# A change to a kernel

A Trainium2 kernel in Tile for eight cores. Each change is traced through the code before it is run; then its result is given, and at the end why.

## The inputs

From the reference program:

~~~python
kernel_name = 'mk_adaln_attn_ffn_d1_seqx_r4_553b1d'
~~~

The reference program's inputs, by name, type and shape, before any split over the cores:

~~~text
x: bfloat16 [8, 512, 256]
cond_1024: bfloat16 [8, 256]
L0_cond_Wx: bfloat16 [256, 256]
L0_cond_Wh: bfloat16 [256, 256]
L0_cond_b: bfloat16 [256]
L0_attn_A_log: bfloat16 [64]
L0_attn_D: bfloat16 [256]
L0_attn_C_re: bfloat16 [256, 64]
L0_attn_C_im: bfloat16 [256, 64]
L0_attn_log_dt: bfloat16 [256]
L0_cond2_W_f: bfloat16 [256, 256]
L0_cond2_b_f: bfloat16 [256]
L0_cond2_W_i: bfloat16 [256, 256]
L0_cond2_b_i: bfloat16 [256]
L0_cond2_W_h: bfloat16 [256, 256]
L0_cond2_b_h: bfloat16 [256]
L0_ffn_router_w: bfloat16 [256, 16]
L0_ffn_router_b: bfloat16 [16]
L0_ffn_w_gate: bfloat16 [16, 256, 352]
L0_ffn_w_up: bfloat16 [16, 256, 352]
L0_ffn_w_down: bfloat16 [16, 352, 256]
L0_ffn_sw_gate: bfloat16 [256, 352]
L0_ffn_sw_up: bfloat16 [256, 352]
L0_ffn_sw_down: bfloat16 [352, 256]
~~~

## The kernel

This version passes the check below. Parts that the changes do not touch are left out, as marked.

~~~python
import ml_dtypes
import numpy as np
import concourse.bass as bass
import concourse.tile as tile
from concourse import mybir
from concourse.kernels.custom_comms.mesh import tile_mesh_allgather_device
from concourse.replica_groups import get_cc_xor_peer_info
F32, F16, BF = mybir.dt.float32, mybir.dt.float16, mybir.dt.bfloat16
U32, U16, I32 = mybir.dt.uint32, mybir.dt.uint16, mybir.dt.int32
AF = mybir.ActivationFunctionType
OP = mybir.AluOpType
AX = mybir.AxisListType
SYNC = mybir.DependencyInfo(mybir.DependencyClass.Sync, mybir.DependencyReason.DATA)
NOSYNC = mybir.DependencyInfo(mybir.DependencyClass.NoSync, mybir.DependencyReason.SCHED_ONLY)
GROUPS = [list(range(8))]
ALL = ("core_a", "core_b", "hbm")
WARM = 18
NSEG = 64
E = 16
NT = 23
CAP = 640.0
TOL = 2.0 ** -8
NFIX = 16
OOB = 2000.0
def input_shard_spec():
    return {
        "x": (ALL, None, None),
        "cond_1024": (ALL, None),
        "L0_attn_C_re": (ALL, None),
        "L0_attn_log_dt": (ALL,),
    }
def _tables():
    p = np.arange(128)
    base = 8 * (p % 64) + p // 64
    kk = np.arange(512)
    fwd = np.zeros((128, 4, 1024), np.float16)
    for g in range(4):
        t = base + 2 * g
        ang = np.pi * ((t[:, None] * (2 * kk[None, :] + 1)) % 2048) / 1024.0
        fwd[:, g, :512] = np.cos(ang)
        fwd[:, g, 512:] = np.sin(ang)
    l = np.arange(512)
    inv = np.zeros((128, 8, 512), np.float16)
    for q in range(4):
# ... lines 45 to 47 left out
        inv[:, 4 + q, :] = np.sin(ang)
    return fwd, inv, base.astype(np.float32)
def kernel(tc, ins, outs):
    nc = tc.nc
    V, S, P, G, D = nc.vector, nc.scalar, nc.tensor, nc.gpsimd, nc.sync
# ... lines 53 to 69 left out
    mask_d = nc.inline_tensor(np.tile(lower, (1, 128)), name="lowmask")
    xin, out = ins["x"], outs[0]
    pid = nc.sync.partition_id()
    with tc.sbuf_pool(name="sb", bufs=1) as sb, tc.sbuf_pool(name="wk", bufs=2) as wk, \
            tc.psum_pool(name="ps", bufs=1) as ps:
        turns = []
        def pt(tag, shape=(128, 512), dt=F32, name=None):
            if tag == "u":
                tag = "bk"[len(turns) % 2]
                turns.append(tag)
            return ps.tile(list(shape), dt, tag=tag, bufs=2, name=name or "ps_" + tag)
        x_t = sb.tile([128, 4, 256], BF, name="x_t")
        D.dma_start(out=x_t[:], in_=xin[0].rearrange("(i p) d -> p i d", p=128))
        eyeb = sb.tile([128, 128], BF, name="eyeb")
        S.dma_start(out=eyeb[:], in_=eyeb_d[:, :])
        Wx = sb.tile([128, 2, 256], BF, name="Wx")
        D.dma_start(out=Wx[:], in_=ins["L0_cond_Wx"].rearrange("(k p) h -> p k h", p=128))
        Wh = sb.tile([128, 2, 256], BF, name="Wh")
        S.dma_start(out=Wh[:], in_=ins["L0_cond_Wh"].rearrange("(k p) h -> p k h", p=128))
        brow = sb.tile([128, 256], BF, name="brow")
        G.memset(brow[:], 0.0)
        row0 = sb.tile([2, 128], BF, name="row0")
        D.dma_start(out=row0[:], in_=ins["cond_1024"][0].rearrange("(k p) -> k p", p=128))
        G.dma_start(out=brow[0:1, :], in_=ins["L0_cond_b"].rearrange("(o d) -> o d", o=1))
        dtb = sb.tile([128, 16], BF, name="dtb")
        alb = sb.tile([128, 1], BF, name="alb")
        for h in range(2):
            D.dma_start(out=alb[64 * h:64 * h + 64, :], in_=ins["L0_attn_A_log"].rearrange("(n o) -> n o", o=1))
            D.dma_start(out=dtb[64 * h:64 * h + 64, :],
                        in_=ins["L0_attn_log_dt"][16 * h:16 * h + 16].rearrange("(o m) -> o m", o=1).to_broadcast([64, 16]))
        rows = sb.tile([8, 128], BF, name="rows")
        for i, n in enumerate(["L0_attn_D", "L0_cond2_b_f", "L0_cond2_b_i", "L0_cond2_b_h"]):
            G.dma_start(out=rows[2 * i:2 * i + 2, :], in_=ins[n].rearrange("(k p) -> k p", p=128))
        cst = sb.tile([128, 441], F32, name="cst")
        D.dma_start(out=cst[:], in_=cst_d[:, :])
        C16 = sb.tile([16, 2, 64], BF, name="C16")
        G.dma_start(out=C16[:], in_=ins["L0_attn_C_re"].rearrange("(h m) n -> m h n", h=2))
        fwd = sb.tile([128, 4, 1024], F16, name="fwd")
        D.dma_start(out=fwd[:], in_=fwd_d[:, :, :])
        gw_n = {}
        for n in ("W_f", "W_i", "W_h"):
            gw_n[n] = sb.tile([128, 2, 256], BF, name="n" + n)
            D.dma_start(out=gw_n[n][:], in_=ins["L0_cond2_" + n].rearrange("(k p) d -> p k d", p=128))
        inv = sb.tile([128, 8, 512], F16, name="inv", tag="inv")
        D.dma_start(out=inv[:], in_=inv_d[:, :, :])
        lmask = sb.tile([128, 8], F32, name="lmask")
        D.dma_start(out=lmask[:], in_=mask_d[bass.ds(pid, 1), :].rearrange("o (p r) -> (o p) r", p=128))
        rw = sb.tile([128, 2, E], BF, name="rw")
        D.dma_start(out=rw[:], in_=ins["L0_ffn_router_w"].rearrange("(k p) e -> p k e", p=128))
        rbp = sb.tile([128, E], BF, name="rbp")
        G.memset(rbp[:], 0.0)
        D.dma_start(out=rbp[0:1, :], in_=ins["L0_ffn_router_b"].rearrange("(o e) -> o e", o=1))
        wg = sb.tile([128, E + 1, 2, 352], BF, name="wg")
        wu = sb.tile([128, E + 1, 2, 352], BF, name="wu")
        wd = sb.tile([128, E + 1, 3, 256], BF, name="wd")
# ... lines 125 to 127 left out
        D.dma_start(out=wd[:, E, 0:2, :], in_=ins["L0_ffn_sw_down"][0:256].rearrange("(k p) f -> p k f", p=128))
        D.dma_start(out=wd[0:96, E, 2, :], in_=ins["L0_ffn_sw_down"][256:352])
# ... lines 130 to 135 left out
        ones_s = sb.tile([128, 128], BF, name="ones_s")
        V.memset(ones_s[:], 1.0)
        ones4 = sb.tile([128, 256], BF, name="ones4")
        V.memset(ones4[:], 1.0)
        zero = sb.tile([128, 512], F32, name="zero")
        G.memset(zero[:], 0.0)
        rw32 = sb.tile([128, 2, E], F32, name="rw32")
        G.tensor_copy(out=rw32[:], in_=rw[:])
        epsb = sb.tile([128, 1], F32, name="epsb")
        V.memset(epsb[:], 1e-8)
        xP = sb.tile([128, 2, 8, NSEG + 3], BF, name="xP")
# ... lines 147 to 157 left out
        h0v = sb.tile([128, 2], F32, name="h0v")
        vec = sb.tile([128, 8], F32, name="vec")
        Dv, bfv, biv, bhv = (vec[:, 2 * i:2 * i + 2] for i in range(4))
        eyeh = sb.tile([128, 128], F16, name="eyeh")
        V.tensor_copy(out=eyeh[:], in_=eyeb[:])
        hA = [sb.tile([128, 2, 2, 32], F16, name=f"hs{i}") for i in range(2)]
        uT = sb.tile([128, 2, 8, NSEG], F16, name="uT")
        latest = {}
        def seq(engine, inst):
            if engine in latest:
                tc.add_manual_dep(inst.ins, latest[engine].ins.name, NOSYNC, reason="in the order written")
            latest[engine] = inst
            return inst
        def mm(*args, **kw):
            return seq("PE", P.matmul(*args, skip_group_check=True, **kw))
        def turn_pe(*args):
            return seq("PE", P.transpose(*args))
        def act(**kw):
            return seq("ACT", S.activation(**kw))
        u4 = sb.tile([128, 4, 256], F16, name="u4")
        todo = []
        def fft_turn(U, g):
            pu = pt("a", (128, 256), F16, "pu")
            for h in range(2):
                turn_pe(pu[:, 128 * h:128 * h + 128],
                        uT[:, h, 2 * g:2 * g + 2, :].rearrange("p s k -> p (s k)"), eyeh[:])
            V.tensor_copy(out=u4[:, g, :], in_=pu[:])
            todo.extend((U, g, q) for q in (0, 4, 1, 5, 2, 6, 3, 7))
        def fft_queue(n):
            for U, g, q in todo[:n]:
                mm(U[q % 4][:, q // 4, :], lhsT=fwd[:, g, 128 * q:128 * q + 128], rhs=u4[:, g, :],
                   start=(g == 0 and q < 4), stop=(g == 3))
            del todo[:n]
        trib = sb.tile([128, 128], BF, name="trib")
        V.tensor_copy(out=trib[:], in_=cst[:, c_tri:c_tri + 128])
        i128 = sb.tile([128, 128], BF, name="i128")
        V.tensor_copy(out=i128[:], in_=cst[:, c_row:c_row + 128])
        alpha = sb.tile([128, 1], F32, name="alpha")
        dts = sb.tile([128, 16], F32, name="dts")
        nad = sb.tile([128, 16], F32, name="nad")
        arg2 = sb.tile([128, 16, 2, 4], F32, name="arg2")
        E2r = sb.tile([128, 16, 2, 4], F32, name="E2r")
        E2 = sb.tile([128, 16, 2, 2, 4], F16, name="E2")
        V.memset(E2[:], 0.0)
        E1 = sb.tile([128, 16, 2, 64], F16, name="E1", tag="e4")
        Kt = sb.tile([128, 4, 32], F16, name="Kt")
        Kmy = sb.tile([128, 256], F16, name="Kmy")
        Kall = sb.tile([128, 8, 256], F16, name="Kall")
        gwT = {}
        diagD = sb.tile([128, 2, 128], BF, name="diagD")
        def k_scales():
            pv = pt("k", (128, 8), BF, "pv")
            turn_pe(pv[:], rows[:], eyeb[0:8, 0:8])
            V.tensor_copy(out=vec[:], in_=pv[:])
            pc = pt("k", (128, 16), BF, "pc")
            turn_pe(pc[:], C16[:].rearrange("m h n -> m (h n)"), eyeb[0:16, 0:16])
            act(out=alpha[:], in_=alb[:], func=AF.Exp)
            act(out=dts[:], in_=dtb[:], func=AF.Exp)
            V.tensor_scalar(out=nad[:], in0=dts[:], scalar1=alpha[:], scalar2=-1.0, op0=OP.mult, op1=OP.mult)
            V.tensor_tensor(out=arg2[:].rearrange("p m s g -> p m (s g)"), in0=nad[:].unsqueeze(2).to_broadcast([128, 16, 8]),
                            in1=cst[:, c_g2:c_g2 + 8].unsqueeze(1).to_broadcast([128, 16, 8]), op=OP.mult)
            return pc
        def k_phases(pc):
            act(out=E2r[:], in_=arg2[:], func=AF.Exp)
            for h in range(2):
                half = slice(64 * h, 64 * h + 64)
                V.tensor_tensor(out=E2[half, :, h].rearrange("p m s g -> p m (s g)"), in0=E2r[half].rearrange("p m s g -> p m (s g)"),
                                in1=pc[half].unsqueeze(2).to_broadcast([64, 16, 8]), op=OP.mult)
        def k_rates(c):
            arg1 = wk.tile([128, 2, 64], F32, name="arg1", bufs=3)
            V.tensor_tensor(out=arg1[:], in0=nad[:, 2 * c:2 * c + 2].unsqueeze(2).to_broadcast([128, 2, 64]),
                            in1=cst[:, c_base:c_base + 64].unsqueeze(1).to_broadcast([128, 2, 64]), op=OP.mult)
            act(out=E1[:, 2 * c:2 * c + 2, 0, :], in_=arg1[:], func=AF.Exp)
            V.tensor_copy(out=E1[:, 2 * c:2 * c + 2, 1, :], in_=E1[:, 2 * c:2 * c + 2, 0, :])
        kps = {}
        def k_times(part):
            if part == 0:
                kps["pk"] = pt("k", (128, 16, 2, 2, 4), F32, "pk")
            pk = kps["pk"]
            for m in range(4 * part, 4 * part + 4):
                mm(pk[:, m].rearrange("p h s g -> p (h s g)"), lhsT=E1[:, m].rearrange("p s k -> p (s k)"),
                   rhs=E2[:, m].rearrange("p h s g -> p (h s g)"), start=(m == 0), stop=(m == 15))
            if part == 3:
                for s2 in range(2):
                    half = slice(64 * s2, 64 * s2 + 64)
                    for h in range(2):
                        V.tensor_copy(out=Kt[half, :, 16 * h:16 * h + 16].rearrange("p g m -> p m g"), in_=pk[half, :, h, s2, :])
        def k_spectrum(part):
            if part == 0:
                kps["pkf"] = pt("k", (128, 8, 32), F32, "pkf")
            pkf = kps["pkf"]
            for q in (part,):
                for g in range(4):
                    mm(pkf[:, q, :], lhsT=fwd[:, g, 128 * q:128 * q + 128], rhs=Kt[:, g, :],
                       start=(q == 0 and g == 0), stop=(g == 3))
            if part == 7:
                V.tensor_scalar(out=Kmy[:], in0=pkf[:].rearrange("p q m -> p (q m)"), scalar1=1.0 / 512.0, scalar2=None, op0=OP.mult)
                tile_mesh_allgather_device(tc, Kall[:], Kmy[:], "R p f -> S p R f", replica_groups=GROUPS)
        def gate_weights(n):
            gwT[n] = sb.tile([128, 2, 256], BF, name="T" + n)
            pw = pt("a", (128, 2, 256), BF, "pw")
            for k in range(2):
                for h in range(2):
                    turn_pe(pw[:, k, 128 * h:128 * h + 128], gw_n[n][:, h, 128 * k:128 * k + 128], eyeb[:])
            V.tensor_copy(out=gwT[n][:], in_=pw[:])
        xw = [pt("t", (128, 8, 2, 32), F32, f"xw{i}") for i in range(2)]
        def x_part(i, part):
            m, k = part // 3, part % 3
            if k < 2:
                mm(xw[i][:, :, m, :], lhsT=Wx[:, k, 128 * m:128 * m + 128], rhs=xT[:, k, :, 32 * i:32 * i + 32],
                   start=(part == 0), stop=False)
            else:
                mm(xw[i][:, :, m, :], lhsT=brow[:, 128 * m:128 * m + 128], rhs=ones4[:].rearrange("p (s k) -> p s k", k=32),
                   start=False, stop=False)
        between = {2 * j: [] for j in range(WARM + 9)}
        between.update({2 * j + 1: [] for j in range(WARM + 9)})
        def at(j, i, f, *args):
            between[2 * j + i].append(lambda: f(*args))
        def scales():
            kps["pc"] = k_scales()
# ... lines 278 to 288 left out
        U = []
        def start_fft():
            U.extend(pt("u", (128, 2, 256), F32, f"U{i}") for i in range(4))
# ... lines 292 to 300 left out
        def fill(i, j, m):
            if m == 0:
                pr[i, j // 2] = pt("ab"[i], (128, 2, 2, 32), F32, "pr")
            o = pr[i, j // 2][:, :, m, :]
            c = 3 + (j - WARM) // 8 + 32 * i
            s = (j - WARM) % 8
            for k in range(2):
                mm(o, lhsT=Wx[:, k, 128 * m:128 * m + 128], rhs=xP[:, k, s:s + 2, c:c + 32], start=(m == 0 and k == 0), stop=False)
            mm(o, lhsT=brow[:, 128 * m:128 * m + 128], rhs=ones_s[:, 0:64].rearrange("p (s k) -> p s k", s=2), start=False, stop=False)
        guess = sb.tile([128, 2, NSEG], F16, name="guess")
# ... lines 311 to 315 left out
        for j in range(WARM + 8):
# ... lines 317 to 321 left out
            for i in range(2):
                c0 = a if i == 0 else 0
                pre = pr[i, j // 2][:, j % 2] if j < WARM else xw[i][:, d]
                if prev is not None:
                    for k in range(2):
                        for m in range(2):
                            mm(pre[:, m, c0:], lhsT=Wh[:, k, 128 * m:128 * m + 128], rhs=prev[:, i, k, c0:],
                               start=False, stop=(k == 1))
                act(out=nxt[:, i, :, c0:], in_=pre[:, :, c0:], func=AF.Tanh)
                if j >= WARM:
                    V.tensor_copy(out=uT[:, :, d, 32 * i:32 * i + 32], in_=nxt[:, i])
                if j // 2 * 2 + 2 < WARM:
                    fill(i, j // 2 * 2 + 2, j % 2)
                if i == 1 and j == 0:
# ... lines 336 to 338 left out
                    for t in hA:
                        V.tensor_copy(out=t[:, 0, :, 0:3], in_=h0v[:].unsqueeze(2).to_broadcast([128, 2, 3]))
                for f in between[2 * j + i]:
                    f()
# ... lines 343 to 346 left out
        for h in range(2):
            V.tensor_scalar(out=diagD[:, h, :], in0=eyeb[:], scalar1=Dv[:, h:h + 1], scalar2=None, op0=OP.mult)
        gap = sb.tile([128, 2, NSEG - 1], F32, name="gap")
        G.tensor_tensor(out=gap[:], in0=guess[:, :, 1:NSEG], in1=uT[:, :, 7, 0:NSEG - 1], op=OP.subtract)
        G.tensor_tensor(out=gap[:], in0=gap[:], in1=gap[:], op=OP.mult)
        worst = sb.tile([128, 1], F32, name="worst")
        V.reduce_max(out=worst[:], in_=gap[:].rearrange("p m k -> p (m k)"), axis=AX.X)
        bad = sb.tile([128, 1], BF, name="bad")
        V.tensor_scalar(out=bad[:], in0=worst[:], scalar1=TOL * TOL, scalar2=None, op0=OP.is_gt)
        pbad = pt("t", (1, 1), F32, "pbad")
        P.matmul(pbad[:], lhsT=bad[:], rhs=ones_s[:, 0:1], start=True, stop=True)
        nbad = sb.tile([1, 1], I32, name="nbad")
        V.tensor_copy(out=nbad[:], in_=pbad[:])
        apart = nc.values_load(nbad[:], min_val=0, max_val=128,
                               skip_runtime_bounds_check_because="a count of at most 128 partitions")
        Us = sb.tile([128, 4, 2, 256], F16, name="Us", tag="e4")
        Y = sb.tile([128, 2, 4, 256], F16, name="Y")
        x1 = sb.tile([128, 2, 512], F16, name="x1")
        dummy = sb.tile([1, 4], F32, name="dummy")
        def conv(U, preload):
            if preload:
                S.activation(out=dummy[:, 0:1], in_=uT[0:1, 0, 7, 63:64], func=AF.Sigmoid)
            x1p = [pt("a", (128, 512), F32, "x1p") for h in range(2)]
            for h in range(2):
                P.matmul(x1p[h][:], lhsT=eyeb[:], rhs=xT[:, h].rearrange("p s k -> p k s"), start=True, stop=False)
                P.matmul(x1p[h][:], lhsT=diagD[:, h, :], rhs=uT[:, h].rearrange("p s k -> p k s"), start=False, stop=False)
            for i in range(4):
                S.activation(out=Us[:, i], in_=U[i][:], func=AF.Copy)
                uu = Us[:, i].rearrange("p c (r m) -> p c r m", m=32)
                kc, ks = (Kall[:, :, 32 * q:32 * q + 32].unsqueeze(1).to_broadcast([128, 2, 8, 32]) for q in (i, 4 + i))
                tA = wk.tile([128, 2, 256], F16, name="tA")
                tB = wk.tile([128, 2, 256], F16, name="tB")
                V.tensor_tensor(out=tA[:].rearrange("p c (r m) -> p c r m", m=32), in0=uu, in1=kc, op=OP.mult)
                (G if i % 2 == 1 else V).tensor_tensor(out=tB[:].rearrange("p c (r m) -> p c r m", m=32), in0=uu, in1=ks, op=OP.mult)
                V.tensor_tensor(out=Y[:, 0, i], in0=tA[:, 0], in1=tB[:, 1], op=OP.subtract)
                V.tensor_tensor(out=Y[:, 1, i], in0=tB[:, 0], in1=tA[:, 1], op=OP.add)
            if preload:
                scrap = pt("t", (128, 512), F32, "scrap")
                for i in range(3):
                    P.matmul(scrap[:], lhsT=eyeh[:], rhs=Us[:, i].rearrange("p c m -> p (c m)"), start=True, stop=True)
            for i in range(4):
                for c in range(2):
                    for h in range(2):
                        P.matmul(x1p[h][:], lhsT=Y[:, c, i, 128 * h:128 * h + 128], rhs=inv[:, 4 * c + i, :],
                                 start=False, stop=(i == 3 and c == 1))
            S.activation(out=x1[:, 0], in_=x1p[0][:], func=AF.Copy)
            V.tensor_copy(out=x1[:, 1], in_=x1p[1][:])
        conv(U, True)
        with tc.If(apart > 0):
            hc = sb.tile([128, 2], F16, name="hc")
            V.tensor_copy(out=hc[:], in_=h0v[:])
            with tc.For_i(0, NSEG) as kk:
                for s in range(8):
                    pr1 = pt("a", (128, 2), F32, "pr1")
                    for m in range(2):
                        cols = slice(128 * m, 128 * m + 128)
                        for k in range(2):
                            P.matmul(pr1[:, m:m + 1], lhsT=Wx[:, k, cols], rhs=xT[:, k, s, bass.ds(kk, 1)],
                                     start=(m == 0 and k == 0), stop=False, skip_group_check=True)
                        P.matmul(pr1[:, m:m + 1], lhsT=brow[:, cols], rhs=ones_s[:, 0:1], start=False, stop=False,
                                 skip_group_check=True)
                        for k in range(2):
                            P.matmul(pr1[:, m:m + 1], lhsT=Wh[:, k, cols], rhs=hc[:, k:k + 1], start=False, stop=(k == 1),
                                     skip_group_check=True)
                    S.activation(out=hc[:], in_=pr1[:], func=AF.Tanh)
                    V.tensor_copy(out=uT[:, :, s, bass.ds(kk, 1)], in_=hc[:].unsqueeze(2))
            U = [pt("u", (128, 2, 256), F32, f"V{i}") for i in range(4)]
            for g in range(4):
                fft_turn(U, g)
            fft_queue(32)
            conv(U, False)
        hT = sb.tile([128, 2, 512], F32, name="hT")
        hi = sb.tile([128, 2, 512], F16, name="hi")
        gt = sb.tile([128, 16, 512], F32, name="gt", tag="big")
        sf, si, gs, tc1, lnf, L, Gs, Q = ([gt[:, 2 * n + m, :] for m in range(2)] for n in range(8))
        Pn, r = si, Gs
        for m in range(2):
            pg = {}
            for n, tg in (("W_f", "u"), ("W_i", "u"), ("W_h", "t")):
                pg[n] = pt(tg, (128, 512), F32, "pg" + n)
                for k in range(2):
                    P.matmul(pg[n][:], lhsT=gwT[n][:, k, 128 * m:128 * m + 128], rhs=x1[:, k, :],
                             start=(k == 0), stop=(k == 1))
            S.activation(out=sf[m], in_=pg["W_f"][:], func=AF.Sigmoid, bias=bfv[:, m:m + 1])
            last_sig = S.activation(out=si[m], in_=pg["W_i"][:], func=AF.Sigmoid, bias=biv[:, m:m + 1])
            V.scalar_tensor_tensor(out=gs[m], in0=sf[m], scalar=epsb[:], in1=si[m], op0=OP.add, op1=OP.add)
            V.scalar_tensor_tensor(out=sf[m], in0=gs[m], scalar=epsb[:], in1=sf[m], op0=OP.mult, op1=OP.add)
            V.scalar_tensor_tensor(out=tc1[m], in0=pg["W_h"][:], scalar=bhv[:, m:m + 1], in1=si[m],
                                   op0=OP.add, op1=OP.mult)
        load_ln = S.preload_act_table_set("natural_log_exp_and_others")
        tc.add_manual_dep(load_ln.ins, last_sig.ins.name, NOSYNC, reason="one table switch")
        for m in range(2):
            ln = S.activation(out=gs[m], in_=gs[m], func=AF.Ln)
            tc.add_manual_dep(ln.ins, load_ln.ins.name, NOSYNC, reason="one table switch")
            ln = S.activation(out=lnf[m], in_=sf[m], func=AF.Ln)
            tc.add_manual_dep(ln.ins, load_ln.ins.name, NOSYNC, reason="one table switch")
            V.tensor_tensor_scan(out=L[m], data0=lnf[m], data1=gs[m], initial=0.0, op0=OP.add, op1=OP.subtract)
        for m in range(2):
            S.activation(out=r[m], in_=gs[m], func=AF.Exp, scale=-1.0)
            G.tensor_tensor(out=tc1[m], in0=tc1[m], in1=r[m], op=OP.mult)
            (G if m else V).tensor_tensor(out=sf[m], in0=sf[m], in1=r[m], op=OP.mult)
        for m in range(2):
            S.activation(out=Pn[m], in_=L[m], func=AF.Exp, scale=-1.0, bias=L[m][:, 511:512])
            S.activation(out=Q[m], in_=L[m], func=AF.Exp)
        for m in range(2):
            V.tensor_tensor_scan(out=Gs[m], data0=tc1[m], data1=sf[m], initial=0.0, op0=OP.add, op1=OP.mult)
# ... lines 453 to 462 left out
        htok = sb.tile([128, 4, 256], F16, name="htok")
        pht = pt("a", (128, 4, 256), F16, "pht")
        for k in range(2):
            for i in range(4):
                x = P.transpose(pht[:, i, 128 * k:128 * k + 128], hi[:, k, 128 * i:128 * i + 128], eyeh[:])
                tc.add_manual_dep(x.ins, last_pl.ins.name, NOSYNC, reason="router first")
        for i2 in range(2):
            S.activation(out=htok[:, 2 * i2:2 * i2 + 2, :], in_=pht[:, 2 * i2:2 * i2 + 2, :], func=AF.Copy)
        m8 = sb.tile([128, 4, 8], F32, name="m8")
        i8 = sb.tile([128, 4, 8], U32, name="i8")
# ... lines 473 to 476 left out
        ix = sb.tile([128, 2, 4], F32, name="ix")
        V.tensor_copy(out=ix[:], in_=i8[:, :, 0:2].rearrange("p i k -> p k i"))
        iota = cst[:, c_iota:c_iota + E]
        oh = sb.tile([128, 2, 4, E], F32, name="oh")
        V.tensor_tensor(out=oh[:], in0=iota.unsqueeze(1).unsqueeze(1).to_broadcast([128, 2, 4, E]),
                        in1=ix[:].unsqueeze(3).to_broadcast([128, 2, 4, E]), op=OP.is_equal)
        Mb = sb.tile([128, 4, E], BF, name="Mb")
        V.tensor_tensor(out=Mb[:], in0=oh[:, 0], in1=oh[:, 1], op=OP.add)
# ... lines 485 to 487 left out
        ppos = pt("t", (128, 4, E), F32, "ppos")
        P.matmul(ppos[:], lhsT=trib[:], rhs=Mb[:], start=True, stop=False, skip_group_check=True)
        for i in range(3):
            for i2 in range(i + 1, 4):
                last_pos = P.matmul(ppos[:, i2, :], lhsT=ones_s[:], rhs=Mb[:, i, :], start=False, stop=(i == 2), skip_group_check=True)
        gtm = sb.tile([128, E, 4], F32, name="gtm")
        V.tensor_tensor(out=gtm[:], in0=ptot[:].unsqueeze(2).to_broadcast([128, E, 4]),
                        in1=cst[:, c_thr:c_thr + 4].unsqueeze(1).to_broadcast([128, E, 4]), op=OP.is_gt)
        ntl = sb.tile([128, E], F32, name="ntl")
        V.reduce_sum(out=ntl[:], in_=gtm[:], axis=AX.X)
        tend = sb.tile([128, E], F32, name="tend")
        V.tensor_tensor_scan(out=tend[:], data0=ntl[:], data1=zero[:, 0:E], initial=0.0, op0=OP.add, op1=OP.add)
        gst = sb.tile([128, E], F32, name="gst")
        V.tensor_tensor(out=gst[:], in0=tend[:], in1=ntl[:], op=OP.subtract)
        gsl = sb.tile([128, 4, E], F32, name="gsl")
        V.scalar_tensor_tensor(out=gsl[:], in0=gst[:].unsqueeze(1).to_broadcast([128, 4, E]), scalar=128.0, in1=ppos[:],
                               op0=OP.mult, op1=OP.add)
        etm = sb.tile([128, E], F32, name="etm")
        V.tensor_scalar(out=etm[:], in0=tend[:], scalar1=cst[:, c_p:c_p + 1], scalar2=None, op0=OP.is_le)
        etc = sb.tile([128, 1], F32, name="etc")
        V.reduce_sum(out=etc[:], in_=etm[:], axis=AX.X)
        etb = sb.tile([128, 1], BF, name="etb")
        V.tensor_copy(out=etb[:], in_=etc[:])
        pet = pt("a", (1, 32), F32, "pet")
        P.matmul(pet[:], lhsT=etb[:], rhs=eyeb[:, 0:32], start=True, stop=True)
        slot = sb.tile([128, 2, 4], F32, name="slot")
        tmp = sb.tile([128, 2, 4, E], F32, name="slot_tmp")
        V.tensor_tensor(out=tmp[:], in0=oh[:], in1=gsl[:].unsqueeze(1).to_broadcast([128, 2, 4, E]), op=OP.mult)
        V.reduce_sum(out=slot[:], in_=tmp[:], axis=AX.X)
        eti = sb.tile([1, NT], I32, name="eti")
        V.tensor_copy(out=eti[:], in_=pet[:, 0:NT])
        def tile_slots(t0, t1):
            n = t1 - t0
            tau = cst[:, c_tau + t0:c_tau + t1]
            aa = sb.tile([128, 2, n, 4], F32, name=f"aa{t0}")
            for k in range(2):
                V.scalar_tensor_tensor(out=aa[:, k], in0=tau.unsqueeze(2).to_broadcast([128, n, 4]), scalar=-128.0,
                                       in1=slot[:, k].unsqueeze(1).to_broadcast([128, n, 4]), op0=OP.mult, op1=OP.add)
            V.scalar_tensor_tensor(out=aa[:], in0=aa[:], scalar=-128.0, in1=aa[:], op0=OP.mult, op1=OP.max)
            last = V.tensor_tensor(out=stau[:, t0:t1], in0=aa[:, 0], in1=aa[:, 1], op=OP.min)
            in0t = sb.tile([128, n, 4], F32, name=f"in0t{t0}")
            V.tensor_tensor(out=in0t[:], in0=aa[:, 0], in1=aa[:, 1], op=OP.is_lt)
            V.tensor_tensor(out=rdst[:, t0:t1], in0=cst[:, c_dst:c_dst + 4].unsqueeze(1).to_broadcast([128, n, 4]), in1=in0t[:],
                            op=OP.subtract)
            return last
        stau = sb.tile([128, NT, 4], BF, name="stau")
        rdst = sb.tile([128, NT, 4], F16, name="rdst")
        routed = tile_slots(0, NFIX)
        def load_experts(t0, t1):
            _, regs = nc.values_load_multi_w_load_instructions(
                eti[0:1, t0:t1], engines=[mybir.EngineType.PE], min_val=0, max_val=E,
                skip_runtime_bounds_check_because="a count of at most 16 thresholds")
            return list(regs)
        ev = dict(zip(range(NFIX), load_experts(0, NFIX)))
        ET = mybir.EngineType
        over = nc.values_load(eti[0:1, NFIX:NFIX + 1], engines=[ET.PE, ET.Activation, ET.DVE, ET.Pool], min_val=0, max_val=E,
                              skip_runtime_bounds_check_because="a count of at most 16 thresholds")
        cnt = sb.tile([128, E], F32, name="cnt")
        x = V.tensor_copy(out=cnt[:], in_=ptot[:])
        tc.add_manual_dep(x.ins, routed.ins.name, NOSYNC, reason="routing first")
        call = sb.tile([128, 8, E], F32, name="call")
        tile_mesh_allgather_device(tc, call[:], cnt[:], "R p f -> S p R f", replica_groups=GROUPS)
        dl = sb.tile([128, 4, E], F32, name="dl")
        x = V.tensor_tensor(out=dl[:], in0=pl[:], in1=m8[:, :, 0:1].to_broadcast([128, 4, E]), op=OP.subtract)
        ex = sb.tile([128, 4, E], F32, name="ex")
        last_exp = S.activation(out=ex[:], in_=dl[:], func=AF.Exp)
        basep = sb.tile([128, 4, 256], F32, name="basep", tag="e4")
        acts = sb.tile([128, 3, 512], BF, name="acts")
        for f in range(3):
            w_f = min(128, 352 - 128 * f)
            pgt = pt("u", (128, 512), F32, "pgt")
            pup = pt("u", (128, 512), F32, "pup")
            for (pp_, w_) in ((pgt, wg), (pup, wu)):
                for k in range(2):
                    x = P.matmul(pp_[0:w_f, :], lhsT=w_[:, E, k, 128 * f:128 * f + w_f], rhs=hi[:, k, :], start=(k == 0), stop=(k == 1))
                    tc.add_manual_dep(x.ins, (last_pl if f < 1 else last_pos).ins.name, NOSYNC, reason="routing first")
            sg = wk.tile([128, 512], BF, name="sg", bufs=2)
            sl = S.activation(out=sg[0:w_f, :], in_=pgt[0:w_f, :], func=AF.Silu)
            tc.add_manual_dep(sl.ins, last_exp.ins.name, NOSYNC, reason="one table switch")
            su = wk.tile([128, 512], BF, name="su", bufs=2)
            S.activation(out=su[0:w_f, :], in_=pup[0:w_f, :], func=AF.Copy)
            G.tensor_tensor(out=acts[0:w_f, f, :], in0=su[0:w_f, :], in1=sg[0:w_f, :], op=OP.mult)
        comb = nc.dram_tensor("comb", [1024, 256], BF)
        acts3 = [sb.tile([128, 384], BF, name=f"act{i}") for i in range(3)]
        for t in acts3:
            G.memset(t[:, 352:384], 0.0)
        pidx = pt("t", (128, NT), F32, "pidx")
        scat = []
        def dispatch(t):
            Pm = wk.tile([128, 4, 128], F16, name="Pm", bufs=3)
            V.tensor_tensor(out=Pm[:], in0=i128[:].unsqueeze(1).to_broadcast([128, 4, 128]),
                            in1=stau[:, t, :].unsqueeze(2).to_broadcast([128, 4, 128]), op=OP.is_equal)
            pxs = pt("a", (128, 2, 128), F32, "pxs")
            for k in range(2):
                for i in range(4):
                    P.matmul(pxs[:, k, :], lhsT=htok[:, i, 128 * k:128 * k + 128], rhs=Pm[:, i, :],
                             start=(k == 0 and i == 0), stop=(i == 3), skip_group_check=True)
            for i in range(4):
                P.matmul(pidx[:, t:t + 1], lhsT=Pm[:, i, :], rhs=rdst[:, t, i:i + 1],
                         start=(t == 0 and i == 0), stop=(i == 3), skip_group_check=True)
            Xs = wk.tile([128, 2, 128], BF, name="Xs", bufs=3)
            S.activation(out=Xs[:], in_=pxs[:], func=AF.Copy)
            return Xs
        def upgate(t, Xs):
            pgt = pt("u", (128, 352), F32, "pgt")
            pup = pt("u", (128, 352), F32, "pup")
            for (pp_, w_) in ((pgt, wg), (pup, wu)):
                for k in range(2):
                    P.matmul(pp_[:], lhsT=Xs[:, k, :], rhs=w_[:, bass.ds(ev[t], 1), k, :].rearrange("p o f -> p (o f)"),
                             start=(k == 0), stop=(k == 1))
            sg = wk.tile([128, 352], BF, name="sgr", bufs=3)
            S.activation(out=sg[:], in_=pgt[:], func=AF.Silu)
            act = acts3[t % 3]
            V.tensor_tensor(out=act[:, 0:352], in0=pup[:], in1=sg[:], op=OP.mult)
            return act,
        def turn(t, act):
            pat = pt("t", (128, 3, 128), BF, "pat")
            for f in range(3):
                P.transpose(pat[:, f, :], act[:, 128 * f:128 * f + 128], eyeb[:])
            actT = wk.tile([128, 3, 128], BF, name="actT", bufs=3)
            V.tensor_copy(out=actT[:], in_=pat[:])
            return actT,
        def down(t, actT):
            py = pt("a", (128, 256), F32, "py")
            for f in range(3):
                P.matmul(py[:], lhsT=actT[:, f, :], rhs=wd[:, bass.ds(ev[t], 1), f, :].rearrange("p o f -> p (o f)"),
                         start=(f == 0), stop=(f == 2))
            dsti = wk.tile([128, 1], U32, name="dsti", bufs=4)
            V.tensor_scalar(out=dsti[:], in0=pidx[:, t:t + 1], scalar1=OOB, scalar2=None, op0=OP.add)
            ysb = wk.tile([128, 256], BF, name="ysb", bufs=4)
            S.activation(out=ysb[:], in_=py[:], func=AF.Copy)
            scat.append(G.indirect_dma_start(out=comb[:, :], out_offset=bass.IndirectOffsetOnAxis(ap=dsti[:], axis=0),
                                             in_=ysb[:], in_offset=None, bounds_check=1023, oob_is_err=False))
        def shared_down(i2):
            po = pt("u", (128, 2, 256), F32, "po")
            for ii in range(2):
                i = 2 * i2 + ii
                for k in range(2):
                    P.matmul(po[:, ii, 128 * k:128 * k + 128], lhsT=x1[:, k, 128 * i:128 * i + 128], rhs=eyeh[:],
                             start=(ii == 0 and k == 0), stop=False, skip_group_check=True)
                    P.matmul(po[:, ii, 128 * k:128 * k + 128], lhsT=hi[:, k, 128 * i:128 * i + 128], rhs=eyeh[:],
                             start=False, stop=False, skip_group_check=True)
                for f in range(3):
                    w_f = min(128, 352 - 128 * f)
                    P.matmul(po[:, ii, :], lhsT=acts[0:w_f, f, 128 * i:128 * i + 128], rhs=wd[0:w_f, E, f, :],
                             start=False, stop=(f == 2), skip_group_check=True)
            S.activation(out=basep[:, 2 * i2:2 * i2 + 2, :], in_=po[:], func=AF.Copy)
        def experts(t0, t1, i0, i1, st):
            for it in range(i0, i1):
                if t0 <= it - 3:
                    down(it - 3, *st.pop(it - 3))
                if t0 <= it - 2 < t1:
                    st[it - 2] = turn(it - 2, *st[it - 2])
                if t0 <= it - 1 < t1:
                    st[it - 1] = upgate(it - 1, st[it - 1])
                if it < t1:
                    st[it] = dispatch(it)
                if it in (1, 2):
                    shared_down(it - 1)
        st = {}
        experts(0, NFIX, 0, NFIX + 3, st)
        with tc.If(over < E):
            tile_slots(NFIX, NT)
            ev.update(zip(range(NFIX, NT), load_experts(NFIX, NT)))
            experts(NFIX, NT, NFIX, NT + 3, {})
        Z = sb.tile([128, 4], F32, name="Z")
        zi = V.reduce_sum(out=Z[:], in_=ex[:], axis=AX.X)
        tc.add_manual_dep(zi.ins, routed.ins.name, NOSYNC, reason="routing first")
        t2e = sb.tile([128, 4, E], F32, name="t2e")
        zi = V.tensor_tensor(out=t2e[:], in0=ex[:], in1=oh[:, 1], op=OP.mult)
        tc.add_manual_dep(zi.ins, routed.ins.name, NOSYNC, reason="routing first")
        e2 = sb.tile([128, 4], F32, name="e2")
        V.reduce_sum(out=e2[:], in_=t2e[:], axis=AX.X)
        den = sb.tile([128, 4], F32, name="den")
        V.scalar_tensor_tensor(out=den[:], in0=Z[:], scalar=1e-9, in1=e2[:], op0=OP.mult, op1=OP.add)
        V.tensor_scalar(out=den[:], in0=den[:], scalar1=1.0, scalar2=None, op0=OP.add)
        v = sb.tile([128, 2, 4], F32, name="v")
        V.reciprocal(out=v[:, 0, :], in_=den[:])
        V.tensor_tensor(out=v[:, 1, :], in0=v[:, 0, :], in1=e2[:], op=OP.mult)
        offm = sb.tile([128, E, 8], F32, name="offm")
        V.tensor_tensor(out=offm[:], in0=call[:].rearrange("p r e -> p e r"),
                        in1=lmask[:].unsqueeze(1).to_broadcast([128, E, 8]), op=OP.mult)
        off = sb.tile([128, E], F32, name="off")
        V.reduce_sum(out=off[:], in_=offm[:], axis=AX.X)
        pos = sb.tile([128, 4, E], F32, name="pos")
        V.scalar_tensor_tensor(out=pos[:], in0=gst[:].unsqueeze(1).to_broadcast([128, 4, E]), scalar=-128.0, in1=gsl[:],
                               op0=OP.mult, op1=OP.add)
        V.tensor_tensor(out=pos[:], in0=pos[:], in1=off[:].unsqueeze(1).to_broadcast([128, 4, E]), op=OP.add)
        V.tensor_scalar(out=pos[:], in0=pos[:], scalar1=CAP, scalar2=None, op0=OP.is_lt)
        wt = sb.tile([128, 2, 4], F32, name="wt")
        V.tensor_tensor(out=tmp[:], in0=oh[:], in1=pos[:].unsqueeze(1).to_broadcast([128, 2, 4, E]), op=OP.mult)
        V.reduce_sum(out=wt[:], in_=tmp[:], axis=AX.X)
        V.tensor_tensor(out=wt[:], in0=wt[:], in1=v[:], op=OP.mult)
        dgw = sb.tile([128, 2, 4, 128], F16, name="dgw")
        for k in range(2):
            for i in range(4):
                G.tensor_scalar(out=dgw[:, k, i, :], in0=eyeh[:], scalar1=wt[:, k, i:i + 1], scalar2=None, op0=OP.mult)
        for a in range(len(scat)):
            for b in range(a):
                tc.declare_no_dep(scat[a].ins, scat[b].ins, reason="their rows are disjoint")
        crow = sb.tile([128, 8, 256], BF, name="crow", tag="inv")
        ld = D.dma_start(out=crow[:], in_=comb[:, :].rearrange("(p r) c -> p r c", p=128))
        for a in scat:
            tc.add_manual_dep(ld.ins, a.ins.name, mybir.DependencyInfo(mybir.DependencyClass.Sync, mybir.DependencyReason.DATA), reason="rows scattered")
        mine = sb.tile([128, 4, 256], BF, name="mine")
        for i2 in range(2):
            po = pt("a", (128, 2, 256), F32, "po")
            first = True
            for ii in range(2):
                i = 2 * i2 + ii
                for k in range(2):
                    P.matmul(po[:, ii, :], lhsT=dgw[:, k, i, :], rhs=crow[:, 2 * i + k, :],
                             start=first, stop=(k == 1), skip_group_check=True)
                    first = False
            V.tensor_tensor(out=mine[:, 2 * i2:2 * i2 + 2, :], in0=po[:], in1=basep[:, 2 * i2:2 * i2 + 2, :], op=OP.add)
        every = sb.tile([128, 8, 4, 256], BF, name="every", tag="big")
        with tc.collective(replica_groups=GROUPS, shared_outs=[every[:]], sems=2) as cc:
            for arm in tc.SwitchCoreId([ET.Pool]):
                rank = arm.logical % 8
                def to_first(r):
                    return get_cc_xor_peer_info(arm.logical - rank + r, r, node_id_4=arm.node_id_4)
                peer = to_first(rank)
                for i2 in range(2):
                    cc.remote_dma(every[:, rank, 2 * i2:2 * i2 + 2, :], mine[:, 2 * i2:2 * i2 + 2, :], remote_sem=cc.sems[i2],
                                  pid=peer.peer_pid, routing_id=peer.peer_routing_id, dma_engine_mask=peer.peer_dma_mask)
                if rank == 0:
                    for i2 in range(2):
                        cc.wait_inc(cc.sems[i2], sum(to_first(r).peer_dma_mask.bit_count() for r in range(8)),
                                    acquire=[every[:, :, 2 * i2:2 * i2 + 2, :]])
        with tc.If(pid == 0):
            for i2 in range(2):
                for r8 in range(8):
                    D.dma_start(out=out[r8, 256 * i2:256 * i2 + 256].rearrange("(i p) c -> p i c", p=128),
                                in_=every[:, r8, 2 * i2:2 * i2 + 2, :])
~~~

## The check

Each version is built for the chip and then run in the instruction-level simulator with its race detector on. The run must end, and the outputs must be finite and agree with the reference within bounds. A version can fail by a data race, a semaphore race, a deadlock, NaN or inf, wrong values, a read of memory that it has not written, or a refusal by the build. The simulator fills memory that was never written with NaN and refuses most reads of bytes that still belong to an earlier tile. Tile gives a tile its slot at its first write; tiles of one tag take their slots in the order in which the code first writes them, while other ready work may be reordered; a deadlock over slots is found when the kernel is built. The race detector takes semaphore waits and drains, with what follows from them, as order. Queue order serves between TensorE's matmuls and transposes, except in the row-tile case below; on another engine it does not order a compute instruction's write after an earlier compute instruction's read, whatever the distance. It also counts as data races, when nothing orders them, two engines on one PSUM bank and 32-partition quadrant, reads included; two matmuls from different row tiles of one tiling mode into one bank and quadrant; and two Pool instructions in which different Q7 cores both read or both write the same 16 partitions, the cores being counted from each operand's start partition. A wait on an engine's compute instruction covers its earlier compute instructions. Most reads of SBUF or PSUM bytes last written under another tensor's name are refused, padding included.

## Change 1, to the kernel above

~~~diff
--- before.py
+++ after.py
@@ -21,6 +21,7 @@
 CAP = 640.0
 TOL = 2.0 ** -8
 NFIX = 16
+LATE = 3
 OOB = 2000.0
 def input_shard_spec():
     return {
@@ -104,7 +105,7 @@
         D.dma_start(out=cst[:], in_=cst_d[:, :])
         C16 = sb.tile([16, 2, 64], BF, name="C16")
         G.dma_start(out=C16[:], in_=ins["L0_attn_C_re"].rearrange("(h m) n -> m h n", h=2))
-        fwd = sb.tile([128, 4, 1024], F16, name="fwd")
+        fwd = sb.tile([128, 4, 1024], F16, name="fwd", tag="fwd")
         D.dma_start(out=fwd[:], in_=fwd_d[:, :, :])
         gw_n = {}
         for n in ("W_f", "W_i", "W_h"):
@@ -516,6 +517,7 @@
         V.reduce_sum(out=slot[:], in_=tmp[:], axis=AX.X)
         eti = sb.tile([1, NT], I32, name="eti")
         V.tensor_copy(out=eti[:], in_=pet[:, 0:NT])
+        firsts = {}
         def tile_slots(t0, t1):
             n = t1 - t0
             tau = cst[:, c_tau + t0:c_tau + t1]
@@ -527,6 +529,7 @@
             last = V.tensor_tensor(out=stau[:, t0:t1], in0=aa[:, 0], in1=aa[:, 1], op=OP.min)
             in0t = sb.tile([128, n, 4], F32, name=f"in0t{t0}")
             V.tensor_tensor(out=in0t[:], in0=aa[:, 0], in1=aa[:, 1], op=OP.is_lt)
+            firsts[t0] = in0t
             V.tensor_tensor(out=rdst[:, t0:t1], in0=cst[:, c_dst:c_dst + 4].unsqueeze(1).to_broadcast([128, n, 4]), in1=in0t[:],
                             op=OP.subtract)
             return last
@@ -568,11 +571,18 @@
             S.activation(out=su[0:w_f, :], in_=pup[0:w_f, :], func=AF.Copy)
             G.tensor_tensor(out=acts[0:w_f, f, :], in0=su[0:w_f, :], in1=sg[0:w_f, :], op=OP.mult)
         comb = nc.dram_tensor("comb", [1024, 256], BF)
+        for h in range(2):
+            D.dma_start(out=comb[512 * h:512 * h + 512, :].rearrange("(p r) c -> p (r c)", p=128), in_=zero[:].bitcast(BF))
         acts3 = [sb.tile([128, 384], BF, name=f"act{i}") for i in range(3)]
         for t in acts3:
             G.memset(t[:, 352:384], 0.0)
         pidx = pt("t", (128, NT), F32, "pidx")
         scat = []
+        late = sb.tile([128, LATE, 6, 128], F16, name="late", tag="fwd")
+        turned, late_y = {}, {}
+        wsel = sb.tile([128, LATE, 4], F16, name="wsel")
+        def is_late(t):
+            return NFIX - LATE <= t < NFIX
         def dispatch(t):
             Pm = wk.tile([128, 4, 128], F16, name="Pm", bufs=3)
             V.tensor_tensor(out=Pm[:], in0=i128[:].unsqueeze(1).to_broadcast([128, 4, 128]),
@@ -582,8 +592,14 @@
                 for i in range(4):
                     P.matmul(pxs[:, k, :], lhsT=htok[:, i, 128 * k:128 * k + 128], rhs=Pm[:, i, :],
                              start=(k == 0 and i == 0), stop=(i == 3), skip_group_check=True)
+            if is_late(t):
+                pT = pt("u", (128, 4, 128), F16, "pT")
+                for i in range(4):
+                    P.transpose(pT[:, i, :], Pm[:, i, :], eyeh[:])
+                turned[t] = late[:, t - NFIX + LATE, 0:4, :]
+                S.activation(out=turned[t], in_=pT[:], func=AF.Copy)
             for i in range(4):
-                P.matmul(pidx[:, t:t + 1], lhsT=Pm[:, i, :], rhs=rdst[:, t, i:i + 1],
+                P.matmul(pidx[:, t:t + 1], lhsT=Pm[:, i, :], rhs=wsel[:, t - NFIX + LATE, i:i + 1] if is_late(t) else rdst[:, t, i:i + 1],
                          start=(t == 0 and i == 0), stop=(i == 3), skip_group_check=True)
             Xs = wk.tile([128, 2, 128], BF, name="Xs", bufs=3)
             S.activation(out=Xs[:], in_=pxs[:], func=AF.Copy)
@@ -612,6 +628,12 @@
             for f in range(3):
                 P.matmul(py[:], lhsT=actT[:, f, :], rhs=wd[:, bass.ds(ev[t], 1), f, :].rearrange("p o f -> p (o f)"),
                          start=(f == 0), stop=(f == 2))
+            if is_late(t):
+                wsl = wk.tile([128, 1], F32, name="wsl", bufs=LATE)
+                V.tensor_copy(out=wsl[:], in_=pidx[:, t:t + 1])
+                late_y[t] = late[:, t - NFIX + LATE, 4:6, :].rearrange("p a c -> p (a c)")
+                S.activation(out=late_y[t], in_=py[:], func=AF.Copy, scale=wsl[:])
+                return
             dsti = wk.tile([128, 1], U32, name="dsti", bufs=4)
             V.tensor_scalar(out=dsti[:], in0=pidx[:, t:t + 1], scalar1=OOB, scalar2=None, op0=OP.add)
             ysb = wk.tile([128, 256], BF, name="ysb", bufs=4)
@@ -645,11 +667,7 @@
                 if it in (1, 2):
                     shared_down(it - 1)
         st = {}
-        experts(0, NFIX, 0, NFIX + 3, st)
-        with tc.If(over < E):
-            tile_slots(NFIX, NT)
-            ev.update(zip(range(NFIX, NT), load_experts(NFIX, NT)))
-            experts(NFIX, NT, NFIX, NT + 3, {})
+        experts(0, NFIX, 0, NFIX - LATE, st)
         Z = sb.tile([128, 4], F32, name="Z")
         zi = V.reduce_sum(out=Z[:], in_=ex[:], axis=AX.X)
         tc.add_manual_dep(zi.ins, routed.ins.name, NOSYNC, reason="routing first")
@@ -682,23 +700,32 @@
         for k in range(2):
             for i in range(4):
                 G.tensor_scalar(out=dgw[:, k, i, :], in0=eyeh[:], scalar1=wt[:, k, i:i + 1], scalar2=None, op0=OP.mult)
+        w01 = sb.tile([128, 4], F32, name="w01")
+        V.tensor_tensor(out=w01[:], in0=wt[:, 0], in1=wt[:, 1], op=OP.subtract)
+        wl = sb.tile([128, LATE, 4], F32, name="wl")
+        V.tensor_tensor(out=wl[:], in0=firsts[0][:, NFIX - LATE:], in1=w01[:].unsqueeze(1).to_broadcast([128, LATE, 4]), op=OP.mult)
+        V.tensor_tensor(out=wsel[:], in0=wl[:], in1=wt[:, 1].unsqueeze(1).to_broadcast([128, LATE, 4]), op=OP.add)
+        with tc.If(over < E):
+            tile_slots(NFIX, NT)
+            ev.update(zip(range(NFIX, NT), load_experts(NFIX, NT)))
+            experts(NFIX, NT, NFIX, NT + 3, {})
+        experts(0, NFIX, NFIX - LATE, NFIX, st)
         for a in range(len(scat)):
             for b in range(a):
                 tc.declare_no_dep(scat[a].ins, scat[b].ins, reason="their rows are disjoint")
         crow = sb.tile([128, 8, 256], BF, name="crow", tag="inv")
         ld = D.dma_start(out=crow[:], in_=comb[:, :].rearrange("(p r) c -> p r c", p=128))
         for a in scat:
-            tc.add_manual_dep(ld.ins, a.ins.name, mybir.DependencyInfo(mybir.DependencyClass.Sync, mybir.DependencyReason.DATA), reason="rows scattered")
+            tc.add_manual_dep(ld.ins, a.ins.name, SYNC, reason="rows scattered")
+        experts(0, NFIX, NFIX, NFIX + 3, st)
         mine = sb.tile([128, 4, 256], BF, name="mine")
         for i2 in range(2):
-            po = pt("a", (128, 2, 256), F32, "po")
-            first = True
-            for ii in range(2):
-                i = 2 * i2 + ii
-                for k in range(2):
-                    P.matmul(po[:, ii, :], lhsT=dgw[:, k, i, :], rhs=crow[:, 2 * i + k, :],
-                             start=first, stop=(k == 1), skip_group_check=True)
-                    first = False
+            po = pt("u", (128, 2, 256), F32, "po")
+            parts = [(turned[t][:, i, :], late_y[t], i) for t in range(NFIX - LATE, NFIX - 1) for i in (2 * i2, 2 * i2 + 1)]
+            parts += [(dgw[:, k, i, :], crow[:, 2 * i + k, :], i) for i in (2 * i2, 2 * i2 + 1) for k in range(2)]
+            parts += [(turned[NFIX - 1][:, i, :], late_y[NFIX - 1], i) for i in (2 * i2, 2 * i2 + 1)]
+            for n, (w_, y_, i) in enumerate(parts):
+                P.matmul(po[:, i % 2, :], lhsT=w_, rhs=y_, start=(n == 0), stop=(n >= len(parts) - 2), skip_group_check=True)
             V.tensor_tensor(out=mine[:, 2 * i2:2 * i2 + 2, :], in0=po[:], in1=basep[:, 2 * i2:2 * i2 + 2, :], op=OP.add)
         every = sb.tile([128, 8, 4, 256], BF, name="every", tag="big")
         with tc.collective(replica_groups=GROUPS, shared_outs=[every[:]], sems=2) as cc:
~~~

### Trace

1. Hunks in order.
 - `LATE = 3` is added.
 - `fwd` gets tag "fwd".
 - `firsts` keeps the `in0t` tile by `t0`.
 - Two DMAs write `zero` into DRAM `comb`. `late` ([128,3,6,128] F16) takes tag "fwd". `wsel` and `is_late` are added.
 - `dispatch` for tiles 13..15 transposes `Pm` into `pT` (tag "u", so bank tag b or k), copies it to `late[:, j, 0:4]`, and feeds `wsel` instead of `rdst` into `pidx`.
 - `down` for 13..15 writes `late[:, j, 4:6]` scaled by `wsl`, with no scatter.
 - The expert pipeline is cut at it=13 and it=16. `tc.If(over < E)` moves between the first two pieces.
 - `w01`, `wl` and `wsel` are computed before the If.
 - `po` moves from tag "a" to "u" and sums ten products.

2. Shapes of `late`. `fwd` has 4*1024*2 = 8192 bytes per partition and `late` has 3*6*128*2 = 4608, so the shared slot is big enough. Is `fwd` still read after `late` is first written? The last readers are `fft_queue` and `k_spectrum`, the latest of them `fft_queue(32)` inside `tc.If(apart > 0)`, long before `dispatch(13)`. Reads of `late` touch `[j, 0:4]`, written by the `turned[t]` copy, and `[j, 4:6]`, written by the `late_y[t]` activation. All 18 blocks are written under that name before `po` reads them.

3. Zero DMAs. `comb[512 * h:512 * h + 512, :]` seen as "(p r) c -> p (r c)" has r=4, giving [128,1024] BF. `zero` is [128,512] F32, which as BF is [128,1024]. Both halves cover rows 0..1023. `G.memset(zero[:], 0.0)` supplies the source.

4. Are the scatters ordered after the zeroing? The first scatter writes `comb[:, :]`, overlapping both zero DMAs, and Tile orders overlapping writes. `declare_no_dep` removes only scatter-to-scatter edges. Were a later scatter tied to the zeros only through `scat[0]`, it would still be covered if Pool issued it after the instruction that waited on the zeros' semaphores. The Trainium skill's DMA page says that DMAs sharing a queue are not ordered, but that an issuing engine's wait on the completion semaphore is an order. That is the order used here. The load of `crow` waits on every scatter through `SYNC`.

5. Pipeline, first piece, `experts(0, 16, 0, 13, st)`. At it=0 there is dispatch(0). At it=1 there are upgate(0), dispatch(1) and shared_down(0). At it=12 there are down(9), turn(10), upgate(11) and dispatch(12). What remains in `st` is 10 -> `actT`, 11 -> `acts3[11 % 3]` = `acts3[2]`, and 12 -> `Xs`.

6. Middle piece, inside the If: tiles 16..22 with a fresh dict. `Xs` and `actT` have bufs=3 and one slot of each is held. Does that block the branch? In it, upgate(t) consumes `Xs` before the next dispatch and down(t) consumes `actT` before the next turn. One live tile of each is enough, and slots come from a free pool, so there is no cycle.

7. Same piece, `act = acts3[t % 3]`. upgate(16) writes `acts3[1]`, whose tile 10 was already turned. upgate(17) and upgate(20) write `acts3[2]`, while the data of tile 11 is still waiting there for `turn(11)` at it=13. `acts3` are fixed tiles, so Tile orders the accesses as written and gives no fresh slot. If the branch runs, tile 11's activations are replaced by tile 20's and its scattered rows are wrong. Before the change `st` was drained before the If. This is a real fault on that branch.

8. When does the branch run? `over` is `eti[16]`, the number of experts whose `tend` is at most 16. It is below 16 only if a core's experts need more than 16 tiles of 128. 512 tokens with two choices give 1024 entries, 64 per expert on average. With every expert at 128 or fewer, at most 16 tiles are used. More than 16 needs a crowded expert together with few empty ones. The routing data is not in the printed lines, so this cannot be settled. NFIX = 16 with a guarded overflow suggests a rare path.

9. Third piece, it=13..15: down(10..12) scatter, giving 10 + 3 scatters plus 7 in the If. turn(11..13), upgate(12..14) and dispatch(13..15) follow. Fourth piece: it=16 has down(13), turn(14), upgate(15); it=17 has down(14), turn(15); it=18 has down(15). All sixteen complete, and `late_y` and `turned` have keys 13, 14, 15 before `parts` is built.

10. `wsel` values. `in0t` is 1 when the first choice lies in the tile, so `wsel` = w1 + in0*(w0-w1) picks the right weight, capacity mask included. `firsts[0][:, 13:]` is [128,3,4], which matches. `wsel` is fully written before `dispatch(13)`, and its inputs `wt` and `call` do not depend on late tiles, so no loop of waits arises.

11. `pidx` has its only start at t=0, i=0. Columns 13..15 have clear bits, so i=0 overwrites and i=1..3 add, even when columns 16..22 were written earlier in the If. Each slot gets its token's weight. Empty slots get 0, with `Xs` zero and `py` finite. `pidx` holds one "t" slot and `pat` uses the other.

12. `pT` is (128,4,128) F16, 1024 bytes in one bank. Its F16 transposes have unit step and even length, which the skill's PSUM page gives as the case where each element lands at its own address. A transpose clears the bank's bits, but `pT` has its own bank, so no open sum is hit. Input, identity and output are all F16.

13. The `late_y` activation reads PSUM `py` with `scale=wsl[:]`, a [128,1] F32 SBUF operand. The skill's ScalarE page allows a per-partition scale pointer, and the bias stays immediate. `wsl` is written by VectorE in the same `down`, and Tile adds the wait. The output is F16 in SBUF.

14. `po` is 2048 bytes, one bank. `parts` has 4+4+2 = 10 entries. n=0 starts with half 0; n=1 finds clear bits in half 1 and overwrites; the rest add. The last two stop, one per half. `turned[t][:, i, :]` is [slot, token] and `late_y` is [slot, 256], giving [token, 256]. Late rows of `crow` are zero, so nothing is counted twice. The banks of tags b and k are free once `pgt`/`pup` of tile 15 and `pT` have been read.

15. PE registers: `ev[10..15]` now live across the If beside seven new ones, 13 against 16 at the first load. Space growth is a few hundred bytes.

16. Weighing. The riskiest new access on the ordinary path is the read of unscattered `comb` rows, closed by the two zero DMAs and the wait before the first scatter. The one fault found is `acts3[2]` being overwritten, which needs a core with more than 16 tiles and would give finite wrong values. With about 64 entries per expert the ordinary path is the likelier one, so the forecast is a pass, with wrong values as the main alternative.

Verdict before the run: it passes the check (chance of passing: 70 in 100).

### Result

The version deadlocked.

~~~text
concourse.bass_interp.DeadlockException: Deadlock detected!
Tile Xs_2012 (needed by I-1973, BassTileConditionalBlock from kernel.py::708) is waiting for a slot of tag 'Xs' (without tag= or offset=, a tile's tag is its name) of pool 'wk' (bufs=3); only 1 of that tag's slots is held (by Xs_1933), but this control-flow block can't start until as many are free as its body uses.
If the tiles on a line above must be live at the same time, raise bufs= for their tag or give some of them another tag.
Core 0, ins I-2299, InstMatmult from kernel.py::629 deadlocked waiting for instruction I-2288, InstMatmult from kernel.py::629 to start in instruction I-2299
Core 0, ins I-2300, InstMatmult from kernel.py::629 deadlocked waiting for instruction I-2299, InstMatmult from kernel.py::629 to start in instruction I-2300
Core 0, ins I-2303, InstTensorScalarPtr from kernel.py::638 deadlocked waiting for instruction I-2077, InstTensorScalarPtr from kernel.py::638 to start in instruction I-2303
Core 0, ins I-2303, InstTensorScalarPtr from kernel.py::638 deadlocked waiting for instruction I-2206, InstTensorScalarPtr from kernel.py::638 to start in instruction I-2303
Core 0, ins I-2303, InstTensorScalarPtr from kernel.py::638 dead
~~~

## Trying a fix

The message says that block I-1973 cannot start until tag 'Xs' has as many free slots as its body uses. Xs_1933 holds one of three. `experts(0, NFIX, 0, NFIX - LATE, st)` stops after dispatch(12), so that tile's `Xs` waits for upgate(12) behind `tc.If(over < E)`. The body dispatches seven tiles through the same tag and takes all three slots; step 6 counted only live tiles. The last printed line is cut. The `actT` of tile 10 is held likewise, and `acts3[2]` holds tile 11 while the branch overwrites it, as step 7 found. A repair must carry no pipeline state across the block. Draining tiles 0 to 12 before it cures all three; a larger `bufs=` would leave `acts3` wrong. Tiles 13 to 15 then start empty after the block.

~~~diff
--- before.py
+++ after.py
@@ -668,5 +668,5 @@
                     shared_down(it - 1)
         st = {}
-        experts(0, NFIX, 0, NFIX - LATE, st)
+        experts(0, NFIX - LATE, 0, NFIX, st)
         Z = sb.tile([128, 4], F32, name="Z")
         zi = V.reduce_sum(out=Z[:], in_=ex[:], axis=AX.X)
@@ -710,5 +710,5 @@
             ev.update(zip(range(NFIX, NT), load_experts(NFIX, NT)))
             experts(NFIX, NT, NFIX, NT + 3, {})
-        experts(0, NFIX, NFIX - LATE, NFIX, st)
+        experts(NFIX - LATE, NFIX, NFIX - LATE, NFIX, st)
         for a in range(len(scat)):
             for b in range(a):
~~~

Iterations 13 to 15 of the first call finish tiles 10 to 12, so no `Xs`, `actT` or live `acts3` data crosses the block. The later calls dispatch tiles 13 to 15 once and finish each once; `st` holds 13, 14 and 15 at iteration 16. No space is added, and fewer expert registers stay live. What remains is a fault the deadlock hid, such as the order of zeroing and scatters or the late sums; a pass is likelier. Chance of passing: 77 in 100.

The patched version passed the check.

The pass confirms that the drain removes the slot deadlock; the patched version was not run on a chip. The patch cures the fault and gives up the interleaving of the last stages of tiles 10 to 12 with tiles 13 to 15. Separate `Xs` and `actT` tags and separate `acts3` tiles for tiles 16 to 22 are another way that the code suggests. So the sentence that a repair must carry no pipeline state across the block was too strict: the state may cross if the body can do without its slots and does not rewrite its tiles. By the code, the drain also protects `acts3[2]`, but the run does not show that the branch was taken.

## Why change 1 failed

An If is scheduled as one unit and must get, before it starts, the slots that its body uses. A slot held across it stays held when the tile's last reader is written after it and cannot be moved ahead of it. The message states the first half of this rule; the second follows from the order of first writes within a tag: the `pgt` and `pup` tiles of upgate(12) come after the body's in the same tags. Before the change, `experts(0, NFIX, 0, NFIX + 3, st)` drained `st` first, so no `Xs` or `actT` was held when the If began.

On a chip. The build stops while the instructions are being ordered, so no program exists and nothing reaches a chip.

The trace in hindsight. Step 6 asked the right question and closed it wrongly: "One live tile of each is enough, and slots come from a free pool, so there is no cycle." It never tested whether the If must have its whole slot demand before it starts. Step 5 had already listed the held tiles. Setting `bufs=3` and seven tiles in the branch against one held slot, whose reader is written after the If, shows the risk of a cycle but does not prove it. The message prints no number for the demand; since one of three slots was held and the rest did not suffice, the body's demand was all three.

Step 7 holds: upgate(17) and upgate(20) write `acts3[2]` before `turn(11)`. That fault was not run in the failing version, since the build stopped. Step 16 ranked that data-dependent fault and missed the one certain at build.

To carry over. When a software pipeline is cut so that a `tc.If` stands between a tile's write and its last read, subtract the slots held across the block from `bufs` for each tag the body also uses. Compare what is left with the number of slots that the body uses. The block must get its slots before it starts, even if the written order inside seems to need only one at a time. A held slot is not always fatal: in the version that passes, `pidx` holds one of the two slots of tag "t" across this block, while the body writes seven `pat` tiles in that tag. The body itself also uses `pidx`, which it does not do with tile 12's `Xs`; whether that makes the difference is not shown. A fixed tile that the body rewrites needs the same look: data waiting in it across the block is lost if the branch runs.
